# A change to a kernel

A Trainium2 kernel in raw Bass. Each change is traced through the code before it is run; then its result is given, and at the end why.

## The inputs

The reference program's inputs, by name, type and shape:

~~~text
x: float32 [16, 256, 128]
ctx_1024: float32 [16, 64, 128]
L0_attn_gamma: float32 [128]
L0_attn_w_q: float32 [128, 1024]
L0_attn_w_kv: float32 [128, 2048]
L0_attn_null_kv: float32 [16, 4, 64]
L0_attn_q_scale: float32 [64]
L0_attn_k_scale: float32 [64]
L0_attn_w_out: float32 [1024, 128]
L0_xattn_wq: float32 [16, 8, 8]
L0_xattn_bq: float32 [16, 8]
L0_xattn_wk: float32 [16, 8, 8]
L0_xattn_bk: float32 [16, 8]
L0_xattn_wv: float32 [16, 8, 8]
L0_xattn_bv: float32 [16, 8]
L0_xattn_wo: float32 [128, 128]
L0_xattn_bo: float32 [128]
L0_ffn_W1: float32 [8, 512, 128]
L0_ffn_b1: float32 [8, 512]
L0_ffn_W2: float32 [8, 128, 512]
L0_ffn_b2: float32 [8, 128]
~~~

## The kernel

This version passes the check below. Parts that the changes do not touch are left out, as marked.

~~~python
import math
from contextlib import ExitStack
import numpy as np
import concourse.bass as bass
from concourse import mybir
F32 = mybir.dt.float32
F32R = mybir.dt.float32r
ALU = mybir.AluOpType
ACT = mybir.ActivationFunctionType
AX = mybir.AxisListType
P = 128
NB, SEQ = 16, 256
NT = SEQ // P
H, DH = 16, 64
HP = H // 2
HD = H * DH
NULLS = 2
NN = H * NULLS
CTX = 64
XH, XD = 16, 8
XHALF = 8
GROUPS = 8
INTER = 512
OC = INTER // P
EPS = 1e-5
ATTN_SCALE = 8.0
SEED_SCALE = 65536.0
MASKED = 1e30
QK_CHUNKS = 8
# ... lines 30 to 35 stand in the diff
def slopes():
    start = 2.0 ** (-2.0 ** (-(math.log2(H) - 3.0)))
    return np.array([start * start ** i for i in range(H)], dtype=np.float32)
class Steps:
    def __init__(self, sem):
        self.sem, self.n, self.offset = sem, 0, 0
    def mark(self, ins):
        ins.then_inc(self.sem, 1)
        self.n += 1
    def value(self):
        return self.n + self.offset
    def wait(self, eng):
        eng.wait_ge(self.sem, self.value())
    def enter_loop(self, i, per_turn):
        self.offset, self.before, self.per_turn = i * per_turn, self.n, per_turn
    def leave_loop(self, turns):
        assert self.n - self.before == self.per_turn, ("steps of a turn", self.n - self.before)
        self.n, self.offset = self.before + turns * self.per_turn, 0
def chunks_to(chunks, n, c):
    return len(chunks) * n + sum(k <= c for k in chunks)
def score_heads(t, c):
    n = 4 if t == 0 else 2
    return [2 * (n * (c // 2) + j) + c % 2 for j in range(n)]
def need(eng, sem, value):
    if not (isinstance(value, int) and value <= 0):
        eng.wait_ge(sem, value)
def program(nc, x, ctxT, gamma, w_q, w_kv, wqT, wvT, wout, nk, nvT, q_scale, k_scale,
            xwq, xwk, xwv, xbq, xbk, xbv, xwoT, xbo, w1b, w2T, b2, ident_in, dist_in, nullbias_in,
            hmask_in, hmask2_in, out):
    with ExitStack() as ctx:
        def sb(name, shape, dt=F32):
            return ctx.enter_context(nc.sbuf_tensor(name, shape, dt))
        def sem(name):
            return ctx.enter_context(nc.semaphore(name))
        psS = [ctx.enter_context(nc.psum_tensor(f"psS{k}", [P, 512], F32)) for k in range(2)]
        psT = [ctx.enter_context(nc.psum_tensor(f"psT{k}", [P, 512], F32)) for k in range(2)]
        psJ = [ctx.enter_context(nc.psum_tensor(f"psJ{k}", [P, 512], F32)) for k in range(2)]
        psY = [ctx.enter_context(nc.psum_tensor(f"psY{k}", [P, 512], F32)) for k in range(2)]
        ident = sb("ident", [P, P])
        alibi = sb("alibi", [P, H, SEQ])
        nullbias = sb("nullbias", [P, NT, NN])
        hmask = sb("hmask", [P, XH])
# ... lines 78 to 129 left out
        r1 = sb("r1", [P, NT, P])
        x1 = sb("x1", [P, NT, P])
# ... lines 132 to 149 left out
        LN = ("ln1", "ln2", "ln3", "ln4")
# ... lines 151 to 224 left out
        pT_copied_dve = sem("pT_copied_dve")
        y_added = sem("y_added")
        xqT_split = sem("xqT_split")
        kx_split = sem("kx_split")
        x1_ready = sem("x1_ready")
# ... lines 230 to 251 left out
        pT_copied_act = sem("pT_copied_act")
# ... lines 253 to 291 left out
        def _(sp):
# ... lines 293 to 325 left out
            def iteration(i, w, g):
# ... lines 327 to 337 left out
                if a:
                    sp.wait_ge(y_added, NT * (i + 1))
# ... lines 340 to 349 left out
        def _(pe):
# ... lines 351 to 385 left out
            def context_kv():
                pe.wait_ge(g_loaded, 16 * 11)
                for k in range(6):
                    take(f'J{k % 2}', *((kx_split, k + 1) if k < 4 else (kvx_copied, k + 1)))
                    pe.matmul(psJ[k % 2][:], xw[:, 2 + k // 2, :], ctxT_s[:, 512 * (k % 2):512 * (k % 2) + 512],
                              start=True, stop=True).then_inc(kvx_ready, 1)
# ... lines 392 to 397 left out
            def project_qk(n, c):
# ... lines 399 to 403 left out
                if c in QK_ACT:
                    take(f'J{c % 2}', qk_copied_act, chunks_to(QK_ACT, n, c))
                else:
                    take(f'J{c % 2}', qk_copied_dve, chunks_to(QK_DVE, n, c))
                tok, col = slice(P * t, P * (t + 1)), slice(512 * j, 512 * (j + 1))
                split_product(psJ[c % 2][:], xnT_hi[:, tok], xnT_lo[:, tok],
                              wqk_hi[:, col], wqk_lo[:, col]).then_inc(qk_ready, 1)
            def project_nulls(n):
                if isinstance(n, int) and n == 0:
                    pe.wait_ge(wn_split, 1)
                take('J0', nullraw_copied, n + 1)
                for t in range(NT):
                    tok = slice(P * t, P * (t + 1))
                    mm = split_product(psJ[0][:, NN * t:NN * (t + 1)], xnT_hi[:, tok], xnT_lo[:, tok],
                                       wn_hi[:], wn_lo[:])
                mm.then_inc(nullraw_ready, 1)
            def project_v(n, c):
                t, j = c // 4, c % 4
                if isinstance(n, int) and n == 0 and c < 4:
                    pe.wait_ge(m_split, 2 * (c // 2) + 2)
                if c in V_ACT:
                    take(f'J{c % 2}', v_copied_act, chunks_to(V_ACT, n, c))
                else:
                    take(f'J{c % 2}', v_copied_dve, chunks_to(V_DVE, n, c))
                tok, col = slice(P * t, P * (t + 1)), slice(512 * j, 512 * (j + 1))
                split_product(psJ[c % 2][:], xnT_hi[:, tok], xnT_lo[:, tok],
                              m_hi[:, col], m_lo[:, col]).then_inc(v_ready, 1)
            def turn_qk(n, c):
                t, half, isk = c // 4, (c // 2) % 2, c % 2
                if half == 0:
                    pe.wait_ge(qk_normed, 2 * NT * n + 2 * t + isk + 1)
                take(f'S{isk}', kT_copied if isk else qT_copied, 2 * NT * n + c // 2 + 1)
                for j in range(4):
                    col = HD * isk + P * (4 * half + j)
                    mm = pe.transpose(psS[isk][:, P * j:P * (j + 1)], qk[t][:, col:col + P], ident[:])
                mm.then_inc(qkT_ready, 1)
            def scores(b, t, c):
                heads, keys = (4, P) if t == 0 else (2, SEQ)
                if t == 0 and c == 0:
                    pe.wait_ge(kT_copied, 2 * NT * b + 1)
                before = 4 * c if t == 0 else H + 2 * c
                k = c % 2
                take(f'S{k}', scores_masked, NT * H * b + before + heads)
                for j, h in enumerate(score_heads(t, c)):
                    r = slice(DH * (h % 2), DH * (h % 2) + DH)
                    mm = pe.matmul(psS[k][:, keys * j:keys * (j + 1)], qT[r, h // 2, P * t:P * (t + 1)],
# ... lines 450 to 459 stand in the diff
                if c >= 2:
                    evacuated(b, c - 2)
                for j in range(4):
                    blk = 4 * (c - first) + j
                    h, kt = blk // (t + 1), blk % (t + 1)
                    mm = pe.transpose(psT[c % 2][:, P * j:P * (j + 1)], pr[t][:, h, P * kt:P * (kt + 1)], ident[:])
                mm.then_inc(probsT_ready, 1)
            def weigh_values(b, c):
                t, first = (0, 0) if c < TILE_PC[0] else (1, TILE_PC[0])
                if c == 0:
                    pe.wait_ge(v_copied_dve, len(V_DVE) * (b + 1))
                    pe.wait_ge(v_copied_act, len(V_ACT) * (b + 1))
                    need(pe, h2_added, b - 1)
                evacuated(b, c)
                for j in range(4):
                    blk = 4 * (c - first) + j
                    h, kt = blk // (t + 1), blk % (t + 1)
                    mm = pe.matmul(psY[t][:, 0:P], pT[c % 4][:, P * j:P * (j + 1)], val[:, kt, P * h:P * (h + 1)],
                                   start=(blk == 0), stop=False)
                mm.then_inc(pv_done, 1)
            def turn_nulls(b, t):
                pe.wait_ge(pnn_ready, NT * b + t + 1)
                take('J1', pnT_copied, NT * b + t + 1)
                pe.transpose(psJ[1][0:NN, 0:P], pnn[:, t, :], ident[:]).then_inc(nullT_ready, 1)
            def weigh_nulls(b, t):
# ... lines 485 to 491 stand in the diff
                mm.then_inc(x1T_ready, 1)
            def cross_q(b):
                pe.wait_ge(x1T_copied, b + 1)
                take('J1', xqT_split, b + 1)
                for half in range(2):
                    mm = pe.matmul(psJ[1][:, SEQ * half:SEQ * (half + 1)], xw[:, half, :], x1T[:], start=True, stop=True)
                mm.then_inc(xqT_ready, 1)
            def cross_scores(b, k):
                t, half = k // 2, k % 2
                if k == 0:
                    pe.wait_ge(xqT_split, b + 1)
                    pe.wait_ge(kexp_ready, b + 1)
                take(f'S{half}', xs_sub, XC * b + k + 1)
                tok = slice(P * t, P * (t + 1))
                pe.matmul(psS[half][:], xqT_hi[:, half, tok],
                          kexp[:, half, :, :].rearrange("p h k -> p (h k)"), start=True, stop=False)
                pe.matmul(psS[half][:], xqT_lo[:, half, tok],
                          kexp[0:DH, half, :, :].rearrange("p h k -> p (h k)"),
                          start=False, stop=True).then_inc(xscores_ready, 1)
            def cross_values(b, c):
                pe.wait_ge(vexp_ready, b + 1)
                take(f'J{c}', xv_copied, 2 * b + c + 1)
                for j in range(4):
                    p = 4 * c + j
                    mm = pe.matmul(psJ[c][:, P * j:P * (j + 1)],
                                   vexp[:, 2 * p:2 * p + 2, :].rearrange("p h k -> p (h k)"), xwo[:],
                                   start=True, stop=True)
                mm.then_inc(xv_ready, 1)
            def merge_ffn(g):
                pe.wait_ge(ffn_loaded, 48 * (g + 1))
                take('J0', w12raw_copied, 2 * g + 2)
                for c in range(OC):
                    mm = pe.matmul(psJ[0][:, 0:P + 1], w2s[:, c, :], w1s[:, c, :], start=(c == 0), stop=(c == OC - 1))
                mm.then_inc(w12raw_ready, 1)
            def turn_ffn(g):
                pe.wait_ge(w12raw_copied, 2 * g + 2)
                take('J1', w12_copied, g + 1)
                for k in range(2):
                    mm = pe.transpose(psJ[1][:, P * k:P * (k + 1)], w12raw[:, k, :], ident[:])
                mm.then_inc(w12_ready, 1)
            def turn_cross_probs(b, k):
# ... lines 533 to 586 left out
            def iteration(i, w, g):
                d, a, c, e = stages(i)
                read['J0'] = (x2T_copied, i - 1) if e else (v_copied_act, chunks_to(V_ACT, i, 4))
                read['J1'] = (v_copied_act, chunks_to(V_ACT, i, 5))
# ... lines 591 to 598 left out
                scores(i, 0, 3)
                if a:
                    project_qk(i + 1, 0)
                for k in range(3):
                    scores(i, 1, k)
                    if a:
                        project_qk(i + 1, k + 1)
                scores(i, 1, 3)
                turn_probs(i, 0)
                scores(i, 1, 4)
                turn_probs(i, 1)
                turn_nulls(i, 0)
                for k in range(4):
                    weigh_values(i, k)
                    if k < 3:
                        scores(i, 1, 5 + k)
                    if k < 2:
                        turn_probs(i, k + 2)
                weigh_nulls(i, 0)
                if c:
                    cross_scores(i - 1, 0)
                if a:
                    project_qk(i + 1, 4)
                if c:
                    cross_scores(i - 1, 1)
                if a:
                    project_qk(i + 1, 5)
                    project_qk(i + 1, 6)
                if c:
                    cross_scores(i - 1, 2)
                if a:
                    project_qk(i + 1, 7)
                if c:
                    cross_values(i - 1, 0)
                    cross_scores(i - 1, 3)
                else:
                    context_kv()
                turn_probs(i, 4)
                if c:
                    cross_values(i - 1, 1)
                turn_probs(i, 5)
                for k in range(4, PC):
# ... lines 641 to 653 stand in the diff
                    pe.wait_ge(y_added, NT * i + 1)
                    turn_cross_probs(i - 1, 0)
                    turn_cross_probs(i - 1, 1)
                for k in range(4):
                    if a and k < 3:
                        project_v(i + 1, k)
                    if c:
                        weigh_cross_values(i - 1, k)
                        if k < 2:
                            turn_cross_probs(i - 1, k + 2)
                    if k == 1:
                        x1_turn(i)
                    if k == 2:
                        cross_q(i)
                for k in range(4):
                    if a:
                        turn_qk(i + 1, 2 * k)
                        turn_qk(i + 1, 2 * k + 1)
                    if a and k < 3:
                        project_v(i + 1, 3 + k)
                    if c and k == 2:
                        x2_turn(i - 1)
                    if c and k == 3:
                        feed_forward(i - 1, g)
            schedule(pe, iteration)
            b = NB - 1
            read.clear()
            for k in range(2):
                cross_scores(b, k)
            for k in range(2):
                cross_values(b, k)
            for k in range(2):
                cross_scores(b, k + 2)
            turn_cross_probs(b, 0)
            turn_cross_probs(b, 1)
            for k in range(4):
                weigh_cross_values(b, k)
                if k < 2:
                    turn_cross_probs(b, k + 2)
            x2_turn(b)
            feed_forward(b, GROUPS - 1)
        @block.vector
        def _(dve):
# ... lines 697 to 702 left out
            def ln_begin(name, src, tiles, count):
                for t in tiles:
                    steps.mark(dve.bn_stats(st[name][:, t, :], src[:, t, :]))
                wait_apart(dve_step, steps.value())
                for t in tiles:
                    steps.mark(dve.bn_aggr(mv[name][:, t, :], st[name][:, t, :]))
                steps.wait(dve)
                a, z = tiles[0], tiles[-1] + 1
                dve.tensor_scalar(ve[name][:, a:z], mv[name][:, a:z, 1], EPS, None, ALU.add).then_inc(var_ready[name], 1)
# ... lines 712 to 717 left out
            def ln_end(name, src, dst, tiles, count):
                dve.wait_ge(seed_ready[name], count)
                a, z = tiles[0], tiles[-1] + 1
                steps.mark(newton(sd[name][:, a:z], ve[name][:, a:z], nw[name][:, a:z], rs[name][:, a:z], 0.5))
                steps.wait(dve)
                for t in tiles:
                    last = dve.tensor_scalar(dst[:, t, :], src[:, t, :], mv[name][:, t, 0:1], rs[name][:, t:t + 1],
                                             ALU.subtract, ALU.mult)
                    if t != tiles[-1]:
                        steps.mark(last)
                return last
# ... lines 729 to 780 left out
            def ln1_begin(n):
                dve.wait_ge(xin_loaded, 16 * (n + 1))
                ln_begin("ln1", xin, (0, 1), n + 1)
            def ln1_end(n):
                ln_end("ln1", xin, xn, (0, 1), n + 1).then_inc(xn_ready, 1)
# ... lines 786 to 800 left out
            def norms(n, t):
                dve.wait_ge(qkseed_ready, NT * n + t + 1)
                newton(seedq[:, t, :], ssq[:, t, :], newt[:, t, :], rn[:, t, :], 0.5 * SEED_SCALE).then_inc(rn_ready, 1)
# ... lines 804 to 814 left out
                steps.wait(dve)
            def copy_qk(n, c):
                t, j = c // 4, c % 4
                dve.wait_ge(qk_ready, QK_CHUNKS * n + c + 1)
                dve.tensor_copy(qk[t][:, 512 * j:512 * (j + 1)], psJ[c % 2][:]).then_inc(qk_copied_dve, 1)
            def copy_v(n, c):
                dve.wait_ge(v_ready, V_CHUNKS * n + c + 1)
                dve.tensor_copy(val[:, c // 4, 512 * (c % 4):512 * (c % 4) + 512], psJ[c % 2][:]).then_inc(v_copied_dve, 1)
            def copy_qT(n, k):
                t, half = k // 2, k % 2
                dve.wait_ge(qkT_ready, 4 * NT * n + 2 * k + 1)
                dve.tensor_copy(qT[:, 4 * half:4 * half + 4, P * t:P * (t + 1)],
                                psS[0][:].rearrange("p (c k) -> p c k", c=4)).then_inc(qT_copied, 1)
            def mask_scores(b, t, chunks):
                keys = P if t == 0 else SEQ
                for c in chunks:
                    wait_apart(scores_ready, PC * b + (0 if t == 0 else TILE_PC[0]) + c + 1)
                    for j, h in enumerate(score_heads(t, c)):
                        dve.tensor_tensor_reduce(pr[t][:, h, :], psS[c % 2][:, keys * j:keys * (j + 1)],
                                                 alibi[:, h, SEQ - keys:SEQ], 1.0, nullmin[:, t, h:h + 1],
                                                 ALU.add, ALU.min, nmin[:, t, h:h + 1]).then_inc(scores_masked, 1)
            def null_shift(b, t):
                dve.wait_ge(scores_masked, NT * H * b + H * (t + 1))
                dve.tensor_tensor(nulld[:, t, :].rearrange("p (h n) -> p h n", n=NULLS),
                                  nmin[:, t, :].unsqueeze(2).broadcast_to([P, H, NULLS]),
                                  nullneg[:, t, :].rearrange("p (h n) -> p h n", n=NULLS),
                                  ALU.subtract).then_inc(nulld_ready, 1)
            def denominators(b, t):
                dve.wait_ge(pn_ready, NT * b + t + 1)
                steps.mark(dve.tensor_reduce(den[:, t, :], dparts[:, t], AX.X, ALU.add))
                steps.wait(dve)
                dve.reciprocal(rden[:, t, :], den[:, t, :]).then_inc(rden_ready, 1)
                dve.wait_ge(rden_ready, NT * b + t + 1)
                dve.tensor_tensor(pnn[:, t, :].rearrange("p (h n) -> p h n", n=NULLS), dparts[:, t, :, 1:1 + NULLS],
                                  rden[:, t, :].unsqueeze(2).broadcast_to([P, H, NULLS]),
                                  ALU.mult).then_inc(pnn_ready, 1)
            def copy_pT(b, c):
                dve.wait_ge(probsT_ready, PC * b + c + 1)
                need(dve, pv_done, PC * b + c - 3)
                dve.tensor_copy(pT[c % 4][:], psT[c % 2][:]).then_inc(pT_copied_dve, 1)
            def add_y(b, t):
                dve.wait_ge(y_ready, NT * b + t + 1)
# ... lines 857 to 867 stand in the diff
                    low = kTx[DH:P, k // 2, 512 * (k % 2):512 * (k % 2) + 512]
                    dve.scalar_tensor_tensor(out=low, in0=psJ[k % 2][DH:P, :], scalar=xb[DH:P, 2 + k // 2:3 + k // 2],
                                             in1=low.bitcast(F32), op0=ALU.add, op1=ALU.subtract).then_inc(kx_split, 1)
            def split_xqT(b):
                dve.wait_ge(xqT_copied, 2 * (b + 1))
                for half in range(2):
                    last = dve.scalar_tensor_tensor(out=xqT_lo[:, half, :], in0=psJ[1][0:DH, SEQ * half:SEQ * (half + 1)],
                                                    scalar=xb[0:DH, half:half + 1],
                                                    in1=xqT_hi[0:DH, half, :].bitcast(F32), op0=ALU.add, op1=ALU.subtract)
                    if half == 0:
                        steps.mark(last)
                last.then_inc(xqT_split, 1)
            def cross_shift(b, k):
                t, half = k // 2, k % 2
                hs = slice(8 * half, 8 * half + 8)
                dve.wait_ge(xscores_ready, XC * b + k + 1)
                s = psS[half][:].rearrange("p (h k) -> p h k", h=8)
                steps.mark(dve.tensor_reduce(xmax[:, t, hs], s, AX.X, ALU.max))
                steps.wait(dve)
                dve.tensor_tensor(xp[t][:, hs, :], s, xmax[:, t, hs].unsqueeze(2).broadcast_to([P, 8, CTX]),
                                  ALU.subtract).then_inc(xs_sub, 1)
            def cross_denominators(b, t):
                dve.wait_ge(xexp_done, NT * b + t + 1)
                steps.mark(dve.tensor_reduce(xden[:, t, :], xp[t][:], AX.X, ALU.add))
                steps.wait(dve)
                dve.reciprocal(xrden[:, t, :], xden[:, t, :]).then_inc(xrden_ready, 1)
            def add_y2(b):
                dve.wait_ge(xpv_done, XC * (b + 1))
                dve.wait_ge(x1b_ready, b + 1)
                dve.tensor_tensor(r2[:], psY[0][:, 0:SEQ].rearrange("p (t d) -> p t d", t=NT), x1b[:],
                                  ALU.add).then_inc(y2_added, 1)
            def ln3_begin(b):
                dve.wait_ge(y2_added, b + 1)
                ln_begin("ln3", r2, (0, 1), b + 1)
            def ln3_end(b):
                ln_end("ln3", r2, x2, (0, 1), b + 1).then_inc(x2_ready, 1)
            def add_h2(b):
                dve.wait_ge(h2_ready, b + 1)
                dve.wait_ge(x2b_ready, b + 1)
                dve.tensor_tensor(r3[:], psY[0][:, 0:SEQ].rearrange("p (t d) -> p t d", t=NT), x2b[:],
                                  ALU.add).then_inc(h2_added, 1)
                dve.wait_ge(h2_added, b + 1)
                ln_begin("ln4", r3, (0, 1), b + 1)
            def ln4_end(b):
                need(dve, stored, 16 * b)
                ln_end("ln4", r3, x3, (0, 1), b + 1).then_inc(x3_ready, 1)
# ... lines 914 to 929 left out
            norms(0, 0)
# ... lines 931 to 936 left out
            norms(0, 1)
            split_m(3)
            copy_null_v()
            copy_v(0, 2)
# ... lines 941 to 944 left out
            null_scores(0)
            copy_qT(0, 2)
            copy_qT(0, 3)
            dve.wait_ge(alibi_ready, H)
            ln1_begin(1)
            ln1_end(1)
            def iteration(i, w, g):
                d, a, c, e = stages(i)
                need(dve, probsT_ready, PC * (i - 1) + TILE_PC[0])
                mask_scores(i, 0, (0, 1))
                if a:
                    split_xnT(i + 1)
                mask_scores(i, 0, (2, 3))
                if a:
                    copy_qk(i + 1, 0)
                null_shift(i, 0)
                need(dve, probsT_ready, PC * i)
                for k in range(8):
                    mask_scores(i, 1, (k,))
                    if k == 0 and a:
                        copy_qk(i + 1, 1)
                    if k == 1:
                        denominators(i, 0)
                    if k == 2 and a:
                        copy_qk(i + 1, 3)
                    if k == 3:
                        copy_pT(i, 0)
                    if k == 4 and e:
                        ln4_end(i - 2)
                    if k == 5:
                        copy_pT(i, 2)
                null_shift(i, 1)
                if c:
                    cross_shift(i - 1, 0)
                denominators(i, 1)
                if c:
                    cross_shift(i - 1, 1)
                if c:
                    cross_shift(i - 1, 2)
                add_y(i, 0)
                if c:
# ... lines 986 to 998 stand in the diff
                if c:
                    cross_denominators(i - 1, 1)
# ... lines 1001 to 1021 stand in the diff
                    copy_v(i + 1, 2)
                split_xqT(i)
                if c:
                    add_y2(i - 1)
                if a:
                    copy_qT(i + 1, 0)
                if c:
                    ln3_begin(i - 1)
                if a:
                    copy_qT(i + 1, 1)
                if c:
                    ln3_end(i - 1)
                if a:
                    copy_qT(i + 1, 2)
                    copy_qT(i + 1, 3)
                if c:
                    add_h2(i - 1)
            schedule(dve, iteration, steps, DVE_STEPS_A_TURN)
            b = NB - 1
            ln4_end(b - 1)
            for k in range(XC):
                cross_shift(b, k)
            cross_denominators(b, 0)
            cross_denominators(b, 1)
            add_y2(b)
            ln3_begin(b)
            ln3_end(b)
            add_h2(b)
            ln4_end(b)
        @block.scalar
        def _(act):
            steps = Steps(act_step)
            act.preload_act_table_set("natural_log_exp_and_others")
            def rsqrt_seed(v, tmp, res, scale):
                steps.mark(act.activation(tmp, v, ACT.Ln, scale=scale))
                steps.wait(act)
                return act.activation(res, tmp, ACT.Exp, scale=-0.5)
            def ln_seed(name, tiles, count):
                act.wait_ge(var_ready[name], count)
                a, z = tiles[0], tiles[-1] + 1
                rsqrt_seed(ve[name][:, a:z], lv[name][:, a:z], sd[name][:, a:z], 1.0).then_inc(seed_ready[name], 1)
# ... lines 1063 to 1072 left out
            def context_kv():
                act.wait_ge(g_loaded, 16 * 11)
                for k in range(6):
                    act.wait_ge(kvx_ready, k + 1)
                    col = slice(512 * (k % 2), 512 * (k % 2) + 512)
                    dst = kTx[:, k // 2, col] if k < 4 else vTx[:, col]
                    act.activation(dst, psJ[k % 2][:], ACT.Identity,
                                   bias=xb[:, 2 + k // 2:3 + k // 2]).then_inc(kvx_copied, 1)
# ... lines 1081 to 1084 left out
            def square_qk(n, t, half):
                act.wait_ge(qk_copied_act, chunks_to(QK_ACT, n, 4 * t + 2 * half + 1))
                act.wait_ge(qk_copied_dve, chunks_to(QK_DVE, n, 4 * t + 2 * half + 1))
                if half == 0:
                    need(act, ssq_ready, NT * n + t)
                col = slice(HD * half, HD * (half + 1))
                act.activation(sq[:, col], qk[t][:, col], ACT.Square).then_inc(qk_squared, 1)
            def qk_seed(n, t):
                act.wait_ge(ssq_ready, NT * n + t + 1)
                rsqrt_seed(ssq[:, t, :], lnq[:, t, :], seedq[:, t, :], SEED_SCALE).then_inc(qkseed_ready, 1)
# ... lines 1095 to 1098 left out
            def copy_v(n, c):
                act.wait_ge(v_ready, V_CHUNKS * n + c + 1)
                act.activation(val[:, c // 4, 512 * (c % 4):512 * (c % 4) + 512], psJ[c % 2][:],
                               ACT.Copy).then_inc(v_copied_act, 1)
# ... lines 1103 to 1121 left out
            def copy_pT(b, c):
                act.wait_ge(probsT_ready, PC * b + c + 1)
                need(act, pv_done, PC * b + c - 3)
                act.activation(pT[c % 4][:], psT[c % 2][:], ACT.Copy).then_inc(pT_copied_act, 1)
# ... lines 1126 to 1136 left out
            def copy_xv(b, c):
                act.wait_ge(xv_ready, 2 * b + c + 1)
                act.activation(xv[:, 4 * c:4 * c + 4, :].rearrange("p c d -> p (c d)"), psJ[c][:],
                               ACT.Copy).then_inc(xv_copied, 1)
# ... lines 1141 to 1148 left out
            def copy_xpT(b, k):
                act.wait_ge(xprobsT_ready, XC * b + k + 1)
                need(act, xpv_done, XC * b + k - 1)
                act.activation(xpT[k % 2][:], psT[k % 2][:], ACT.Copy).then_inc(xpT_copied, 1)
# ... lines 1153 to 1155 left out
            ln_seed("ln1", (0, 1), 1)
# ... lines 1157 to 1162 left out
            square_qk(0, 0, 0)
            copy_qk(0, 6)
            square_qk(0, 0, 1)
            copy_qk(0, 7)
            qk_seed(0, 0)
            square_qk(0, 1, 0)
            square_qk(0, 1, 1)
            copy_nullraw(0)
            copy_v(0, 0)
            copy_v(0, 1)
            qk_seed(0, 1)
            make_alibi(range(8, H))
            copy_v(0, 3)
            act.wait_ge(kscale_ready, 1)
            for k in range(2 * NT):
                copy_kT(0, k)
                if k < 2:
                    copy_v(0, 4 + k)
            ln_seed("ln1", (0, 1), 2)
            def iteration(i, w, g):
                d, a, c, e = stages(i)
                copy_v(i, 6)
                exponentials(i, 0, (0,))
                copy_v(i, 7)
                exponentials(i, 0, (1,))
                exponentials(i, 0, (2,))
                exponentials(i, 0, (3,))
                null_exponentials(i, 0)
                exponentials(i, 1, (0,))
                exponentials(i, 1, (1,))
                if a:
                    copy_qk(i + 1, 2)
                exponentials(i, 1, (2, 3))
                copy_pnT(i, 0)
                copy_pT(i, 1)
                exponentials(i, 1, (4, 5))
                copy_pT(i, 3)
                exponentials(i, 1, (6, 7))
                null_exponentials(i, 1)
                if a:
                    copy_qk(i + 1, 4)
                    copy_qk(i + 1, 5)
                    copy_qk(i + 1, 6)
                if c:
                    cross_exponentials(i - 1, 0)
# ... lines 1208 to 1228 stand in the diff
                if a:
                    qk_seed(i + 1, 0)
                copy_pT(i, 9)
                if w:
# ... lines 1233 to 1252 stand in the diff
                copy_xqT(i)
                if a:
                    copy_kT(i + 1, 0)
                    copy_v(i + 1, 3)
                if c:
                    ln_seed("ln3", (0, 1), i)
                if a:
                    copy_kT(i + 1, 1)
                    copy_v(i + 1, 4)
                    copy_kT(i + 1, 2)
                    copy_v(i + 1, 5)
                if c:
                    copy_x2T(i - 1)
                if a:
                    copy_kT(i + 1, 3)
                if c:
                    ln_seed("ln4", (0, 1), i)
            schedule(act, iteration, steps, ACT_STEPS_A_TURN)
            b = NB - 1
            cross_exponentials(b, 0)
            copy_xv(b, 0)
            copy_xv(b, 1)
            cross_exponentials(b, 1)
            for k in range(XC):
                copy_xpT(b, k)
            ln_seed("ln3", (0, 1), NB)
            copy_x2T(b)
            ln_seed("ln4", (0, 1), NB)
        @block.gpsimd
        def _(pool):
            def norm_qk(n, t):
                pool.wait_ge(rn_ready, NT * n + t + 1)
                for k in range(2):
                    v = qk[t][:, HD * k:HD * (k + 1)].rearrange("p (h d) -> p h d", d=DH)
                    pool.tensor_tensor(v, v, rn[:, t, H * k:H * (k + 1)].unsqueeze(2).broadcast_to([P, H, DH]),
                                       ALU.mult).then_inc(qk_normed, 1)
            def norm_probs(b, t):
                pool.wait_ge(exp_done, NT * H * b + H * (t + 1))
                pool.wait_ge(rden_ready, NT * b + t + 1)
                heads = 4 if t == 0 else 2
                for c in range(TILE_PC[t]):
                    hs = slice(heads * c, heads * (c + 1))
                    pool.tensor_tensor(pr[t][:, hs, :], pr[t][:, hs, :],
                                       rden[:, t, hs].unsqueeze(2).broadcast_to([P, heads, P * (t + 1)]),
                                       ALU.mult).then_inc(probs_normed, 1)
            def norm_cross(b):
                for t in range(NT):
                    pool.wait_ge(xrden_ready, NT * b + t + 1)
                    pool.tensor_tensor(xp[t][:], xp[t][:], xrden[:, t, :].unsqueeze(2).broadcast_to([P, XH, CTX]),
                                       ALU.mult).then_inc(xprobs_normed, 1)
            def spread_context(b):
                mask = hmask[:].unsqueeze(2).broadcast_to([P, XH, CTX])
                if isinstance(b, int):
                    col = slice(CTX * b, CTX * (b + 1))
                else:
                    col = bass.ds(CTX * b, CTX)
                if isinstance(b, int) and b == 0:
                    pool.wait_ge(kx_split, 4)
                    pool.wait_ge(kvx_copied, 6)
                need(pool, xscores_ready, XC * b)
                pool.tensor_tensor(kexp[:], hmask2[:].unsqueeze(1).unsqueeze(3).broadcast_to([P, 2, XHALF, CTX]),
                                   kTx[:, :, col].bitcast(F32).unsqueeze(2).broadcast_to([P, 2, XHALF, CTX]),
                                   ALU.mult).then_inc(kexp_ready, 1)
                need(pool, xv_ready, 2 * b)
# ... lines 1317 to 1323 stand in the diff
            def x2_plus_bias(b, g):
                pool.wait_ge(x2_ready, b + 1)
                pool.wait_ge(w12_copied, g + 1)
                need(pool, h2_added, b)
                pool.tensor_tensor(x2b[:], x2[:], w12[:, 1:2, :].broadcast_to([P, NT, P]),
                                   ALU.add).then_inc(x2b_ready, 1)
            norm_qk(0, 0)
            norm_qk(0, 1)
            def iteration(i, w, g):
                d, a, c, e = stages(i)
                norm_probs(i, 0)
                norm_probs(i, 1)
                if c:
                    norm_cross(i - 1)
                if a:
                    norm_qk(i + 1, 0)
                    norm_qk(i + 1, 1)
                spread_context(i)
                x1_plus_bias(i)
                if c:
                    x2_plus_bias(i - 1, g)
# ... lines 1345 to 1352 stand in the diff
    import concourse.bacc as bacc
    from concourse.bass_utils import run_bass_kernel_spmd
    def pairs(w):
        return w.reshape(HP, P, w.shape[1]).transpose(1, 0, 2)
    def block_diagonal(w):
        w = np.asarray(w)
        m = np.zeros((P, P), w.dtype)
        for h in range(XH):
            m[XD * h:XD * (h + 1), XD * h:XD * (h + 1)] = w[h].T
        return m
    def halves_twice(m):
        m = m.reshape(m.shape[0], 2, DH)
        return np.concatenate([m, m], axis=2)
    w_q, w_kv, w_out = np.asarray(L0_attn_w_q), np.asarray(L0_attn_w_kv), np.asarray(L0_attn_w_out)
    nkv = np.asarray(L0_attn_null_kv).reshape(H, NULLS, 2, DH)
    nvT = np.zeros((HP, 2, DH, H, NULLS), nkv.dtype)
    for h in range(H):
        nvT[h // 2, h % 2, :, h, :] = nkv[h, :, 1].T
    q_pos, k_pos = np.arange(P)[:, None] + P, np.arange(SEQ)[None, :]
    dist = np.where(k_pos > q_pos, MASKED, q_pos - k_pos).astype(np.float32)
    null_dist = (np.arange(SEQ).reshape(NT, P, 1, 1) + NULLS - np.arange(NULLS)).astype(np.float32)
    nullbias = (null_dist * slopes()[None, None, :, None]).reshape(NT, P, NN).transpose(1, 0, 2)
    hmask = (np.arange(P)[:, None] // XD == np.arange(XH)[None, :]).astype(np.float32)
    hmask2 = (np.arange(P)[:, None] % DH // XD == np.arange(XHALF)[None, :]).astype(np.float32)
    arrays = {
        "x": x,
        "ctxT": np.asarray(ctx_1024).reshape(NB * CTX, P).T,
        "gamma": np.asarray(L0_attn_gamma).reshape(P, 1),
        "w_q": w_q,
        "w_kv": w_kv,
        "wqT": pairs(w_q.T),
        "wvT": pairs(w_kv[:, HD:].T),
        "wout": pairs(w_out),
        "nk": nkv[:, :, 0].reshape(NN, DH),
        "nvT": nvT.reshape(HP, P, NN).transpose(1, 0, 2),
        "q_scale": np.asarray(L0_attn_q_scale).reshape(DH, 1),
        "k_scale": np.asarray(L0_attn_k_scale).reshape(DH, 1),
        "xwq": halves_twice(block_diagonal(L0_xattn_wq)),
        "xwk": halves_twice(block_diagonal(L0_xattn_wk)),
        "xwv": block_diagonal(L0_xattn_wv),
        "xbq": halves_twice(np.asarray(L0_xattn_bq).reshape(1, P))[0].T,
        "xbk": halves_twice(np.asarray(L0_xattn_bk).reshape(1, P))[0].T,
# ... lines 1395 to 1414 left out
~~~

## The check

Each version is built for the chip and then run in the instruction-level simulator with its race detector on. The run must end, and the outputs must be finite and agree with the reference within bounds. A version can fail by a data race, a semaphore race, a deadlock, NaN or inf, wrong values, a read of memory that it has not written, or a refusal by the build. The simulator fills memory that was never written with NaN and refuses most reads of bytes that still belong to an earlier tile.

## Change 1, to the kernel above

~~~diff
--- before.py
+++ after.py
@@ -30,6 +30,7 @@
 V_CHUNKS = 8
 QK_DVE, QK_ACT = (0, 1, 3), (2, 4, 5, 6, 7)
 V_DVE, V_ACT = (2,), (0, 1, 3, 4, 5, 6, 7)
+PT_DVE, PT_ACT = (0, 2, 6, 8, 10), (1, 3, 4, 5, 7, 9, 11)
 PC = 12
 TILE_PC = (4, 8)
 XC = 4
@@ -450,10 +451,10 @@
                                    kT[r, h // 2, 0:keys], start=True, stop=True)
                 mm.then_inc(scores_ready, 1)
             def evacuated(b, c):
-                if c % 2 == 0:
-                    pe.wait_ge(pT_copied_dve, (PC // 2) * b + c // 2 + 1)
+                if c in PT_DVE:
+                    pe.wait_ge(pT_copied_dve, chunks_to(PT_DVE, b, c))
                 else:
-                    pe.wait_ge(pT_copied_act, (PC // 2) * b + c // 2 + 1)
+                    pe.wait_ge(pT_copied_act, chunks_to(PT_ACT, b, c))
             def turn_probs(b, c):
                 t, first = (0, 0) if c < TILE_PC[0] else (1, TILE_PC[0])
                 pe.wait_ge(probs_normed, PC * b + c + 1)
@@ -485,7 +486,7 @@
                 pe.wait_ge(pnT_copied, NT * b + t + 1)
                 pe.matmul(psY[t][:, 0:P], pnT[:, t, :], null_v[:], start=False, stop=True).then_inc(y_ready, 1)
             def x1_turn(b):
-                pe.wait_ge(x1_ready, NT * (b + 1))
+                pe.wait_ge(x1_ready, b + 1)
                 take('J1', x1T_copied, b + 1)
                 for t in range(NT):
                     mm = pe.transpose(psJ[1][:, P * t:P * (t + 1)], x1[:, t, :], ident[:])
@@ -641,13 +642,13 @@
                     weigh_values(i, k)
                     if k + 2 < PC:
                         turn_probs(i, k + 2)
-                    if a and k == 4:
+                    if a and k == 5:
                         project_nulls(i + 1)
-                    if w and k == 5:
+                    if w and k == 6:
                         merge_ffn(g)
-                    if w and k == 7:
+                    if w and k == 8:
                         turn_ffn(g)
-                    if k == 8:
+                    if k == 9:
                         turn_nulls(i, 1)
                 weigh_nulls(i, 1)
                 if c:
@@ -857,11 +858,11 @@
                 if t == 0:
                     dve.wait_ge(xres_loaded, 16 * (b + 1))
                 dve.tensor_tensor(r1[:, t, :], psY[t][:, 0:P], xres[:, t, :], ALU.add).then_inc(y_added, 1)
-            def ln2_begin(b, t):
-                dve.wait_ge(y_added, NT * b + t + 1)
-                ln_begin("ln2", r1, (t,), NT * b + t + 1)
-            def ln2_end(b, t):
-                ln_end("ln2", r1, x1, (t,), NT * b + t + 1).then_inc(x1_ready, 1)
+            def ln2_begin(b):
+                dve.wait_ge(y_added, NT * (b + 1))
+                ln_begin("ln2", r1, (0, 1), b + 1)
+            def ln2_end(b):
+                ln_end("ln2", r1, x1, (0, 1), b + 1).then_inc(x1_ready, 1)
             def split_context_k():
                 for k in range(4):
                     dve.wait_ge(kvx_copied, k + 1)
@@ -986,13 +987,11 @@
                     cross_shift(i - 1, 3)
                 else:
                     split_context_k()
-                copy_pT(i, 4)
                 if a:
                     sum_squares(i + 1, 0, 0)
-                copy_pT(i, 6)
-                if a:
                     sum_squares(i + 1, 0, 1)
                     floor_squares(0)
+                copy_pT(i, 6)
                 if c:
                     cross_denominators(i - 1, 0)
                 copy_pT(i, 8)
@@ -1001,21 +1000,19 @@
                 if a:
                     norms(i + 1, 0)
                 copy_pT(i, 10)
-                ln2_begin(i, 0)
                 if a:
                     sum_squares(i + 1, 1, 0)
                     sum_squares(i + 1, 1, 1)
                     floor_squares(1)
-                ln2_end(i, 0)
+                add_y(i, 1)
+                ln2_begin(i)
+                if a:
+                    norms(i + 1, 1)
+                ln2_end(i)
                 if d:
                     ln1_begin(i + 2)
                 if a:
-                    norms(i + 1, 1)
-                add_y(i, 1)
-                ln2_begin(i, 1)
-                if a:
                     null_scores(i + 1)
-                ln2_end(i, 1)
                 if d:
                     ln1_end(i + 2)
                 if a:
@@ -1208,21 +1205,22 @@
                 if a:
                     copy_qk(i + 1, 7)
                     square_qk(i + 1, 0, 0)
+                copy_pT(i, 4)
                 if c:
                     cross_exponentials(i - 1, 1)
-                    copy_xv(i - 1, 0)
-                else:
+                if a:
+                    square_qk(i + 1, 0, 1)
+                if not c:
                     context_kv()
                 copy_pT(i, 5)
                 if c:
+                    copy_xv(i - 1, 0)
                     copy_xv(i - 1, 1)
-                if a:
-                    square_qk(i + 1, 0, 1)
+                copy_pT(i, 7)
                 if a:
                     copy_nullraw(i + 1)
                 if w:
                     copy_w12raw(g)
-                copy_pT(i, 7)
                 if a:
                     square_qk(i + 1, 1, 0)
                     square_qk(i + 1, 1, 1)
@@ -1233,20 +1231,21 @@
                     copy_w12(g)
                 copy_pnT(i, 1)
                 copy_pT(i, 11)
-                ln_seed("ln2", (0,), NT * i + 1)
                 if c:
                     copy_xpT(i - 1, 0)
+                if a:
+                    qk_seed(i + 1, 1)
+                if c:
                     copy_xpT(i - 1, 1)
-                if a:
-                    qk_seed(i + 1, 1)
+                ln_seed("ln2", (0, 1), i + 1)
+                if a:
                     copy_v(i + 1, 0)
+                if c:
+                    copy_xpT(i - 1, 2)
+                if a:
+                    copy_v(i + 1, 1)
                 if d:
                     ln_seed("ln1", (0, 1), i + 3)
-                if c:
-                    copy_xpT(i - 1, 2)
-                ln_seed("ln2", (1,), NT * i + 2)
-                if a:
-                    copy_v(i + 1, 1)
                 if c:
                     copy_xpT(i - 1, 3)
                 copy_x1T(i)
@@ -1317,7 +1316,7 @@
                 pool.tensor_tensor(vexp[:], mask, vTx[:, col].unsqueeze(1).broadcast_to([P, XH, CTX]),
                                    ALU.mult).then_inc(vexp_ready, 1)
             def x1_plus_bias(b):
-                pool.wait_ge(x1_ready, NT * (b + 1))
+                pool.wait_ge(x1_ready, b + 1)
                 need(pool, y2_added, b)
                 pool.tensor_tensor(x1b[:], x1[:], bo[:].unsqueeze(1).broadcast_to([P, NT, P]),
                                    ALU.add).then_inc(x1b_ready, 1)
@@ -1345,8 +1344,8 @@
             schedule(pool, iteration)
             norm_cross(NB - 1)
             x2_plus_bias(NB - 1, GROUPS - 1)
-DVE_STEPS_A_TURN = 110
-ACT_STEPS_A_TURN = 14
+DVE_STEPS_A_TURN = 106
+ACT_STEPS_A_TURN = 12
 def kernel(x, ctx_1024, L0_attn_gamma, L0_attn_w_q, L0_attn_w_kv, L0_attn_null_kv, L0_attn_q_scale,
            L0_attn_k_scale, L0_attn_w_out, L0_xattn_wq, L0_xattn_bq, L0_xattn_wk, L0_xattn_bk, L0_xattn_wv,
            L0_xattn_bv, L0_xattn_wo, L0_xattn_bo, L0_ffn_W1, L0_ffn_b1, L0_ffn_W2, L0_ffn_b2):
~~~

### Trace

1. The diff, hunk by hunk.
- Constants: `PT_DVE = (0, 2, 6, 8, 10)` and `PT_ACT = (1, 3, 4, 5, 7, 9, 11)` are added.
- PE `evacuated`: its thresholds on `pT_copied_dve` and `pT_copied_act` become `chunks_to` counts.
- PE `x1_turn`: the wait on `x1_ready` drops from `NT * (b + 1)` to `b + 1`.
- PE loop over k: `project_nulls`, `merge_ffn`, `turn_ffn` and `turn_nulls(i, 1)` each move one k later (psJ0, psJ1).
- DVE `ln2_begin`/`ln2_end`: both tiles at once, one increment of `x1_ready` per batch.
- DVE iteration: `copy_pT(i, 4)` goes, `copy_pT(i, 6)` moves after the square sums, and `add_y(i, 1)` and `norms(i + 1, 1)` move.
- ACT iteration, first part: `copy_pT(i, 4)` arrives before the cross block; `context_kv()`, `copy_xv(i - 1, 0)`, `square_qk(i + 1, 0, 1)` and `copy_pT(i, 7)` move.
- ACT iteration, second part: one `ln_seed("ln2", (0, 1), i + 1)` and a new order of `copy_xpT`, `qk_seed`, `copy_v`.
- Pool `x1_plus_bias`: wait on `x1_ready` is `b + 1`.
- Step constants: DVE 110 to 106, ACT 14 to 12.

2. Chunk counts. Do the new tuples match who copies each pT chunk? DVE calls `copy_pT` for 0, 2, 6, 8, 10, five a turn; ACT for 1, 3, 4, 5, 7, 9, 11, seven a turn, in ascending order. `chunks_to(PT_ACT, 0, 4)` is 0 + 3 = 3, met by 1, 3, 4. `chunks_to(PT_DVE, 0, 6)` is 3, met by 0, 2, 6. For b = 7, c = 11, ACT gives 49 + 7 = 56. The counts agree, and each semaphore still has one incrementing engine.

3. `copy_pT` on ACT for chunk 4: it writes `pT[0]` from psT0 after `need(act, pv_done, PC * b + 1)`, so chunk 0 has been weighed. `turn_probs(6)` waits `evacuated(b, 4)` before psT0 is rewritten. Operands match those of chunk 5 on ACT: fp32 PSUM to SBUF, which ScalarE may read and write. Memory ordering holds.

4. ln2. `ln2_begin` now waits `y_added >= NT * (b + 1)`, and both increments come earlier on the same queue, `add_y(i, 0)` and `add_y(i, 1)`. `var_ready["ln2"]` and `seed_ready["ln2"]` count one a turn: at b = 0 the DVE reaches count 1 and ACT waits 1; at b = 15 the count is 16 on both. `x1_ready` reaches b + 1, matching the PE and Pool waits. In `ln_end` all tiles but the last are marked, and the last one carries `x1_ready`. Does that last increment cover tile 0's write? Tile 0's write precedes tile 1's on the same engine queue, as in `ln1_end` with the same `(0, 1)`. The Trainium skill's PSUM page describes the VectorE queue as strict FIFO; whether the tile-0 increment is separately awaited by readers depends on completion order, and ln1, ln3 and ln4 rely on the same form. This is left as a lesser doubt.

5. Step constants. Two separate ln2 passes marked, per tile, one stats, one aggr and one newton result plus the newton-internal steps; a batch halves the newton part and adds one mark between the tiles. The internal marks of `newton` are left out. ACT: `rsqrt_seed` marks once, so two ln2 seeds become one. That is a drop of one per turn in the printed lines, while the constant drops by two. Could `Steps.leave_loop` object? `ln_seed` calls `rsqrt_seed`, one mark each; the old body held ln2 twice, ln1, ln3, ln4, two `qk_seed`: seven marks, and 14 is seven times 2, so a turn spans two iterations. The new six times 2 is 12. The count closes. For DVE, a drop of 4 over two iterations is 2 each: one stats and one aggr pair are unchanged at four marks, newton is called once less, and the added tile-0 mark offsets one, so newton with its closing mark gives 3. That is plausible, with the body of `newton` left out.

6. PE moves. `project_nulls` at k = 5 takes J0, last recorded by `cross_values(i - 1, 0)` as `xv_copied`. ACT reaches `copy_xv(i - 1, 0)` after `copy_pT(i, 5)`, whose transpose is issued before the k loop. `copy_pT(i, 7)` waits for `turn_probs(7)`, issued at k = 5 before `project_nulls`. `copy_nullraw` follows. `merge_ffn` at k = 6 comes after `turn_probs(8)`, which needs `copy_pT(i, 6)` on DVE; DVE needs the square from `square_qk(i + 1, 0, 1)`, now ahead of `copy_pT(i, 5)` on ACT. No cycle in a middle turn with c true.

7. First turn, i = 0. `cross_scores(i - 1, ...)` would index batch -1, so c is false and the else branches run. PE order, unchanged: after `project_qk(i + 1, 7)` comes `else: context_kv()`, and only then `turn_probs(i, 4)`. ACT order, new: `square_qk(i + 1, 0, 0)`, `copy_pT(i, 4)`, `square_qk(i + 1, 0, 1)`, then `if not c: context_kv()`. Can ACT reach its `context_kv` before PE finishes its own?

8. ACT's `copy_pT(0, 4)` begins with `act.wait_ge(probsT_ready, PC * b + c + 1)`, that is 5. By then PE has issued `turn_probs` 0 to 3, so the semaphore stands at 4. The fifth increment is `turn_probs(0, 4)`, behind PE's `context_kv`.

9. PE's `context_kv` runs k = 0 to 5 over psJ0 and psJ1 with `take(f'J{k % 2}', *((kx_split, k + 1) if k < 4 else (kvx_copied, k + 1)))`. The body of `take` is left out, but `read['J0'] = (x2T_copied, i - 1)` at the head of an iteration and the shape of every call show that it waits for the bank's recorded reader and records the next. So k = 0 and k = 1 proceed after the qk copies, and k = 2 on J0 waits `kx_split >= 1`.

10. Who raises `kx_split`? Only DVE's `split_context_k`, which begins each k with `dve.wait_ge(kvx_copied, k + 1)`. Who raises `kvx_copied`? Only ACT's `context_kv`, through `act.activation(dst, psJ[k % 2][:], ACT.Identity, ...)`. That call now sits behind `copy_pT(0, 4)` on ACT's in-order queue.

11. The cycle: ACT waits `probsT_ready >= 5`; PE, which would raise it, waits `kx_split >= 1`; DVE, which would raise that, waits `kvx_copied >= 1`; ACT would raise that after its present wait. No other line increments any of the three in this turn. Before the change ACT's `context_kv()` preceded its first pT copy of this part, and `copy_pT(i, 4)` stood on DVE after `split_context_k()`, so the ring was open.

12. Weighing. The riskiest memory accesses, psT0 read by ACT and J0 reuse, close by their counts. The ln2 batching leaves a minor doubt. The cycle of step 11 occurs in the first turn on any schedule, since each engine issues in order, and stops the run before any output is stored. The forecast is a deadlock in turn 0 among ACT, PE and DVE.

Verdict before the run: it deadlocks (chance of passing: 3 in 100).

### Result

The version deadlocked.

~~~text
DeadlockException: Deadlock detected!
simulate(): machine quiescent with 32 timeline(s) still parked — deadlock:
  core 0 I-3174: parked on SemWait { wait: SyncWait { sync_type: semaphore, id: 177, ant_name: Some("kvx_copied"), wait_mode: sem_ge_imm, wait_value: Some(1), wait_reg: None }, receive_overhead_ns: 7 }
  core 0 I-5055: parked on SemWait { wait: SyncWait { sync_type: semaphore, id: 125, ant_name: Some("probsT_ready"), wait_mode: sem_ge_imm, wait_value: Some(5), wait_reg: None }, receive_overhead_ns: 4 }
  core 0 I-505: parked on SemWait { wait: SyncWait { sync_type: semaphore, id: 161, ant_name: Some("kx_split"), wait_mode: sem_ge_imm, wait_value: Some(1), wait_reg: None }, receive_overhead_ns: 29 }
[cut]
~~~

## Trying a fix

Steps 8 to 11 found it. `probsT_ready` 5 is ACT's `copy_pT(0, 4)`, `kx_split` 1 is PE's `context_kv` at k = 2, and `kvx_copied` 1 is DVE's `split_context_k`. The message is cut after these three. ACT's `context_kv()` has to precede `copy_pT(i, 4)`; that chunk can stay on ACT.

~~~diff
--- before.py
+++ after.py
@@ -1206,11 +1206,11 @@
                     copy_qk(i + 1, 7)
                     square_qk(i + 1, 0, 0)
-                copy_pT(i, 4)
-                if c:
-                    cross_exponentials(i - 1, 1)
-                if a:
-                    square_qk(i + 1, 0, 1)
                 if not c:
                     context_kv()
+                copy_pT(i, 4)
+                if c:
+                    cross_exponentials(i - 1, 1)
+                if a:
+                    square_qk(i + 1, 0, 1)
                 copy_pT(i, 5)
                 if c:
~~~

ACT now raises `kvx_copied` before it waits for `probsT_ready` 5, so DVE can raise `kx_split` and PE can leave `context_kv` and issue `turn_probs(0, 4)`. Turns with c true keep their order. Semaphore counts and step constants are unchanged by the patch. What remains is a fault that the early stop hid: a later ring, or an ordering in the batched ln2. The printed orders show none. Chance of passing: 85 in 100.

The patched version passed the check.

The run confirms that the ring is gone and that no hidden fault stops the simulated run; the patched version was not run on a chip. The patch cures the fault and adds no wait. With `c` true the order stays as the change wrote it. With `c` false `copy_pT(i, 4)` follows `context_kv()`, behind which PE issues `turn_probs(i, 4)` anyway, so the change gives up nothing. No other printed place needs mending.

## Why change 1 failed

A wait in an in-order queue must not stand ahead of an increment that its own producer needs first. Before the change, `context_kv()` led ACT's pT copies of that stretch, and DVE copied chunk 4 after `split_context_k()`. A chip would hang too (not run): each engine runs its own stream, and the Trainium skill's page "Debugging Trainium Hangs" lists unsatisfiable semaphore waits as a cause.

The trace in hindsight. The forecast was right. Steps 7 to 11 decided it and hold: PE's order, the threshold 5 against four chunks, and the closed ring. Step 5 rested on the left-out `newton`, step 6 on the left-out `sum_squares`, step 7 on the left-out `stages`, and step 9 on the left-out `take`; the message agrees with step 9. The patched version keeps the ln2 batching and the step constants 106 and 12. The assert in `leave_loop` holds the counts of step 5 to those constants while the kernel is built, so that doubt closes; the doubt of step 4 closes for the simulator, not for a chip.

To carry over. When an instruction moves within or between in-order queues, take each branch of the body separately, the first turn included, and check that no wait sits ahead of an increment which the producer of that wait needs in order to reach it.
